# A change to a kernel

A Trainium2 kernel in Tile for eight cores. Each change is traced through the code before it is run; then its result is given, and at the end why.

## The inputs

From the reference program:

~~~python
kernel_name = 'mk_recurrent_d1_jaxref_r8_34bced'
_drawn_inputs = setup_float32
def setup_float32(seed: int=0):
    np.random.seed(seed)
    _w = jnp.asarray
    def _L0_attn_setup():
        import jax, jax.numpy as jnp
        import numpy as np
        HIDDEN = 256
        KEY = 256
        EPS = 1e-05
        key = jax.random.key(0)
        k1, k2, k3 = jax.random.split(key, 3)
        B, S = (4, 256)
        x = jax.random.normal(k1, (B, S, HIDDEN), dtype=jnp.float32)
        bq = 1.0 / np.sqrt(HIDDEN)
        qkv = jax.random.uniform(k2, (HIDDEN, KEY * 3), minval=-bq, maxval=bq, dtype=jnp.float32)
        bo = 1.0 / np.sqrt(KEY)
        o_proj = jax.random.uniform(k3, (KEY, HIDDEN), minval=-bo, maxval=bo, dtype=jnp.float32)
        gamma = jnp.ones((HIDDEN,), dtype=jnp.float32)
        beta = jnp.zeros((HIDDEN,), dtype=jnp.float32)
        return {'x': x, 'qkv': qkv, 'o_proj': o_proj, 'gamma': gamma, 'beta': beta}
    _L0_attn_in = _L0_attn_setup()
    def _L0_ffn_setup():
        import jax, jax.numpy as jnp
        import numpy as np
        B, S, H = (2, 64, 256)
        E, I, K = (64, 176, 6)
        NS = 2
        SH_I = I * NS
        key = jax.random.key(0)
        ks = jax.random.split(key, 6)
        s = 0.02
        return {'hidden_states': jax.random.normal(ks[0], (B, S, H), jnp.float32), 'gate_w': jax.random.normal(ks[1], (E, H), jnp.float32) * s, 'experts_w1': jax.random.normal(ks[2], (E, I, H), jnp.float32) * s, 'experts_w2': jax.random.normal(ks[3], (E, H, I), jnp.float32) * s, 'shared_gate_up': jax.random.normal(ks[4], (2 * SH_I, H), jnp.float32) * s, 'shared_down': jax.random.normal(ks[5], (H, SH_I), jnp.float32) * s}
    _L0_ffn_in = _L0_ffn_setup()
    _d = {'L0_attn_x': _L0_attn_in['x'], 'L0_attn_qkv': _L0_attn_in['qkv'], 'L0_attn_o_proj': _L0_attn_in['o_proj'], 'L0_attn_gamma': _L0_attn_in['gamma'], 'L0_attn_beta': _L0_attn_in['beta'], 'L0_ffn_gate_w': _L0_ffn_in['gate_w'], 'L0_ffn_experts_w1': _L0_ffn_in['experts_w1'], 'L0_ffn_experts_w2': _L0_ffn_in['experts_w2'], 'L0_ffn_shared_gate_up': _L0_ffn_in['shared_gate_up'], 'L0_ffn_shared_down': _L0_ffn_in['shared_down']}
    _x0 = _d['L0_attn_x']
    _d['L0_attn_x'] = jax.random.normal(jax.random.fold_in(jax.random.key(0), 1), (8, 256, 256), dtype=_x0.dtype)
    del _x0
    return _d
def setup_float32(seed=0):
    import zlib
    import numpy as np
    out = dict(_drawn_inputs(seed))
    spreads = {'L0_attn_gamma': (1.0, 0.6), 'L0_attn_beta': (0.0, 0.8)}
    factors = {'L0_attn_qkv': 8.0,
     'L0_attn_o_proj': 8.0,
     'L0_ffn_gate_w': 6.305,
     'L0_ffn_experts_w1': 5.911,
     'L0_ffn_experts_w2': 5.885,
     'L0_ffn_shared_gate_up': 5.643,
     'L0_ffn_shared_down': 5.642}
    for name, (base, spread) in spreads.items():
        noise = np.random.default_rng([zlib.crc32(name.encode()), seed]).standard_normal(out[name].shape)
        drawn = base * np.exp(spread * noise) if base else spread * noise
        out[name] = jnp.asarray(drawn.astype(out[name].dtype))
    for name, factor in factors.items():
        out[name] = (out[name] * factor).astype(out[name].dtype)
    return out
def setup_inputs():
    return {k: jnp.asarray(v).astype(jnp.bfloat16) for k, v in setup_float32(0).items()}
~~~

## The kernel

This version passes the check below.

~~~python
import concourse.bass as bass
import concourse.tile as tile
from concourse import mybir
from concourse.libnrt import PhysicalAddress, get_dma_mask_from_physical, logical_to_physical_core_id
from concourse.masks import make_identity
ET = mybir.EngineType
ALU = mybir.AluOpType
AF = mybir.ActivationFunctionType
AX = mybir.AxisListType
def input_shard_spec():
    eight = ("core_a", "core_b", "hbm")
    return {
        "L0_attn_x": (eight, None, None),
    }
def kernel(tc, ins, outs):
    nc = tc.nc
    f32 = mybir.dt.float32
    bf = mybir.dt.bfloat16
    x = ins["L0_attn_x"]
    w1 = ins["L0_ffn_experts_w1"]
    w2 = ins["L0_ffn_experts_w2"]
    sgu = ins["L0_ffn_shared_gate_up"]
    sdn = ins["L0_ffn_shared_down"]
    out = outs[0]
    G = [list(range(8))]
    EPS = 1e-5
    NT = 11
    from contextlib import ExitStack
    C = 48
    NG = C // 16
    with ExitStack() as es:
        sb = es.enter_context(tc.sbuf_pool(name="sb", bufs=1))
        wk = es.enter_context(tc.sbuf_pool(name="wk", bufs=3))
        ps_a = es.enter_context(tc.psum_pool(name="ps_a", bufs=1))
        ps_m = es.enter_context(tc.psum_pool(name="ps_m", bufs=6))
        def bank(shape, dt):
            return ps_m.tile(shape, dt, name="pm")
        xr = [sb.tile([128, 8, C, 2], bf, name=f"xr{j}") for j in range(8)]
        yr = [sb.tile([128, 2, NG, 256], bf, name=f"yr{t}") for t in range(4)]
        oall = [[sb.tile([128, 4, 256], bf, name=f"oall{a}{g}") for g in range(2)] for a in range(2)]
        xo = sb.tile([128, 2, 256], bf, name="xo")
        w1s = sb.tile([128, NT, 256], bf, name="w1s")
        w2s = sb.tile([128, 8, 2, 176], bf, name="w2s")
        w2t = sb.tile([128, 4, 2, 2, 64], bf, name="w2t")
        nc.vector.memset(w2t[:, :, :, :, 48:64], 0.0)
        qkv = sb.tile([128, 2, 768], bf, name="qkv")
        wo = sb.tile([128, 2, 256], bf, name="wo")
        gts = sb.tile([64, 256], bf, name="gts")
        gam = sb.tile([128, 2], bf, name="gam")
        bet = sb.tile([128, 2], bf, name="bet")
        sgs = sb.tile([128, 6, 256], bf, name="sgs")
        sds = sb.tile([128, 2, 352], bf, name="sds")
        nc.sync.dma_start(out=xo[:], in_=x[0].rearrange("(a p) h -> p a h", p=128))
        nc.scalar.dma_start(out=gts[:], in_=ins["L0_ffn_gate_w"][:, :])
        pid = nc.sync.partition_id()
        w1f = w1[bass.ds(pid * 8, 8), :, :].flatten_outer_dims()
        nc.sync.dma_start(out=w1s[:], in_=w1f.rearrange("(m p) h -> p m h", p=128))
        nc.scalar.dma_start(out=gam[:], in_=ins["L0_attn_gamma"].rearrange("(a p) -> p a", p=128))
        nc.scalar.dma_start(out=bet[:], in_=ins["L0_attn_beta"].rearrange("(a p) -> p a", p=128))
        nc.sync.dma_start(out=qkv[:], in_=ins["L0_attn_qkv"][:, :].rearrange("(a p) n -> p a n", p=128))
        nc.sync.dma_start(out=w2s[:], in_=w2[bass.ds(pid * 8, 8), :, :].rearrange("e (p q) i -> p e q i", q=2))
        w2p = w2[bass.ds(pid * 8, 8), :, 128:176].rearrange("(t u) (p q) i -> u q p t i", u=2, q=2)
        for u in range(2):
            for q in range(2):
                nc.sync.dma_start(out=w2t[:, :, q, u, 0:48], in_=w2p[u, q])
        for g in range(2):
            nc.sync.dma_start(
                out=sgs[:, 3 * g : 3 * g + 2], in_=sgu[352 * g : 352 * g + 256, :].rearrange("(m p) h -> p m h", p=128)
            )
            nc.sync.dma_start(out=sgs[0:96, 3 * g + 2], in_=sgu[352 * g + 256 : 352 * g + 352, :])
        nc.sync.dma_start(out=sds[:], in_=sdn[:, :].rearrange("(a p) i -> p a i", p=128))
        nc.sync.dma_start(out=wo[:], in_=ins["L0_attn_o_proj"][:, :].rearrange("(a p) n -> p a n", p=128))
        nc.scalar.preload_act_table(AF.Silu)
        nones = sb.tile([128, 128], bf, name="nones")
        nc.vector.memset(nones[:], -1.0)
        acc = [ps_a.tile([128, 256], f32, name=f"acc{a}") for a in range(2)]
        def warm(n):
            for _ in range(n):
                nc.tensor.matmul(acc[0][:, 0:128], lhsT=nones[:], rhs=nones[:], start=True, stop=True)
        warm(17)
        idb = sb.tile([128, 128], bf, name="idb")
        make_identity(nc, idb[:])
        idf = sb.tile([128, 128], f32, name="idf")
        make_identity(nc, idf[:])
        ones = sb.tile([128, 128], bf, name="ones")
        nc.gpsimd.memset(ones[:], 1.0)
        tri = sb.tile([128, 128], bf, name="tri")
        nc.gpsimd.affine_select(
            out=tri[:], in_=ones[:], pattern=[[1, 128]], compare_op=ALU.is_gt, fill=0.0, base=0, channel_multiplier=-1
        )
        low = sb.tile([128, 128], bf, name="low")
        nc.gpsimd.affine_select(
            out=low[:], in_=ones[:], pattern=[[-1, 128]], compare_op=ALU.is_gt, fill=0.0, base=0, channel_multiplier=1
        )
        dup = sb.tile([128, 64], bf, name="dup")
        nc.gpsimd.tensor_tensor(out=dup[:], in0=idb[:, 0:64], in1=idb[:, 64:128], op=ALU.add)
        i32 = mybir.dt.int32
        kv32 = sb.tile([128, 256], i32, name="kv32")
        nc.gpsimd.iota(kv32[0:64], pattern=[[-1, 256]], base=256, channel_multiplier=0)
        nc.gpsimd.iota(kv32[64:128], pattern=[[-128, 2], [1, 128]], base=129, channel_multiplier=0)
        keyv = sb.tile([128, 256], bf, name="keyv")
        mask = sb.tile([128, 2, 2, 64], bf, name="mask")
        xTi = sb.tile([128, 768, 2], bf, name="xTi")
        nc.vector.memset(xTi[:, 0:256], 0.0)
        nc.vector.memset(xTi[:, 512:768], 0.0)
        xTb = xTi[:, 256:512].rearrange("p t h -> p h t")
        lrep = sb.tile([128, NG, 8, 16], bf, name="lrep")
        nc.vector.memset(lrep[:], 0.0)
        cv32 = sb.tile([128, NG], i32, name="cv32")
        nc.gpsimd.iota(cv32[:], pattern=[[64, NG]], base=8, channel_multiplier=1)
        chi = sb.tile([128, 3], f32, name="chi")
        for q in range(2):
            nc.gpsimd.memset(chi[64 * q : 64 * q + 64, 0:1], -8.0 * q)
            nc.gpsimd.memset(chi[64 * q : 64 * q + 64, 1:2], 1.0 - 2 * q)
            nc.gpsimd.memset(chi[64 * q : 64 * q + 64, 2:3], 2 * q - 1.0)
        cc = es.enter_context(
            tc.collective(
                replica_groups=G,
                shared_outs=[t[:] for t in xr] + [t[:] for t in yr] + [t[:] for ts in oall for t in ts],
                sems=14,
            )
        )
        sem = cc.sems
        es.enter_context(tc.manual_schedule(engines={ET.PE, ET.Activation, ET.DVE, ET.Pool}))
        w1T = sb.tile([128, 2, NT * 128 + 16], bf, name="w1T")
        nc.vector.memset(w1T[:, :, NT * 128 :], 0.0)
        w2T = sb.tile([128, 8, 256], bf, name="w2T")
        w2Tt = sb.tile([128, 4, 256], bf, name="w2Tt")
        sgT = sb.tile([128, 2, 704], bf, name="sgT")
        sdT = sb.tile([128, 3, 256], bf, name="sdT")
        def w1_pe(m0, hhs=(0, 1), p=None):
            k = min(4, NT - m0)
            p = p or bank([128, 2, 4, 128], bf)
            for hh in hhs:
                for m in range(k):
                    nc.tensor.transpose(p[:, hh, m], w1s[:, m0 + m, 128 * hh : 128 * hh + 128], idb[:])
            return m0, k, p
        def w1_ev(mkp, copy):
            m0, k, p = mkp
            copy(out=w1T[:, :, 128 * m0 : 128 * (m0 + k)].rearrange("p a (m i) -> p a m i", i=128), in_=p[:, :, 0:k])
        def w2_go(j, copy):
            p = bank([128, 4, 256], bf)
            for e in range(4):
                for q in range(2):
                    nc.tensor.transpose(p[:, e, 128 * q : 128 * q + 128], w2s[:, j + e, q, 0:128], idb[:])
            copy(out=w2T[:, j : j + 4], in_=p[:])
        def w2_tail(copy):
            p = bank([128, 4, 256], bf)
            for t in range(4):
                for q in range(2):
                    nc.tensor.transpose(p[:, t, 128 * q : 128 * q + 128], w2t[:, t, q].rearrange("p u i -> p (u i)"), idb[:])
            copy(out=w2Tt[:], in_=p[:])
        gT = sb.tile([128, 2, 64], bf, name="gT")
        gs = sb.tile([128, 64], f32, name="gs")
        cv = sb.tile([128, NG + 2], f32, name="cv")
        sel = sb.tile([128, 8, 16, 8], bf, name="sel")
        xn = sb.tile([128, 2, 256], f32, name="xn")
        xnb = sb.tile([128, 2, 256], bf, name="xnb")
        xn2 = sb.tile([128, 2, 256], f32, name="xn2")
        xoT = sb.tile([128, 2, 256], bf, name="xoT")
        mhalf = sb.tile([128, 2, 2], f32, name="mhalf")
        nc.vector.memset(mhalf[:], -0.5)
        mv = sb.tile([128, 2, 2], f32, name="mv")
        rr = sb.tile([128, 8, 2], f32, name="rr")
        m8 = sb.tile([128, 2, 8], f32, name="m8")
        nm = sb.tile([128, 2, 4], f32, name="nm")
        lg = sb.tile([128, 2, 64], f32, name="lg")
        th = sb.tile([128, 2, 64], f32, name="th")
        dn = sb.tile([128, 2, 64], f32, name="dn")
        em = sb.tile([128, 2, 64], f32, name="em")
        pc = sb.tile([128, 2, 128], bf, name="pc")
        posm = pc[:, :, 0:64]
        cb = pc[:, :, 64:128]
        pcT = sb.tile([128, 256], bf, name="pcT")
        key = sb.tile([128, 256], bf, name="key")
        lst = sb.tile([128, C // 2], bf, name="lst")
        idx = sb.tile([128, 8, 8, NG], mybir.dt.uint16, name="idx")
        px = bank([128, 2, 256], bf)
        for a in range(2):
            for hh in range(2):
                nc.tensor.transpose(px[:, hh, 128 * a : 128 * a + 128], xo[:, a, 128 * hh : 128 * hh + 128], idb[:])
        nc.scalar.copy(out=xoT[:], in_=px[:])
        warm(4)
        pg = bank([128, 2, 64], bf)
        for hh in range(2):
            nc.tensor.transpose(pg[:, hh], gts[:, 128 * hh : 128 * hh + 128], idb[0:64, 0:64])
        nc.scalar.copy(
            out=gT[:].rearrange("p h (j r) -> p h j r", r=8), in_=pg[:].rearrange("p h (r j) -> p h j r", j=8)
        )
        pgs = bank([128, 64], f32)
        for hh in range(2):
            nc.tensor.matmul(pgs[:], lhsT=ones[:], rhs=gT[:, hh], start=hh == 0, stop=hh == 1)
        nc.scalar.copy(out=gs[:], in_=pgs[:])
        for a in range(2):
            st = wk.tile([128, 6], f32, name="st")
            nc.vector.bn_stats(out=st[:], in_=xo[:, a])
            nc.vector.bn_aggr(out=mv[:, a], in_=st[:])
        nc.vector.tensor_scalar(out=rr[:, 6], in0=mv[:, :, 1], scalar1=EPS, scalar2=None, op0=ALU.add)
        nc.vector.tensor_scalar(out=rr[:, 7], in0=mv[:, :, 1], scalar1=1.0 + EPS, scalar2=EPS * EPS, op0=ALU.mult, op1=ALU.add)
        nc.vector.tensor_scalar(out=rr[:, 4], in0=mv[:, :, 0], scalar1=-1.0, scalar2=None, op0=ALU.mult)
        nc.gpsimd.tensor_tensor(out=rr[:, 0:2], in0=rr[:, 6:8], in1=mhalf[:], op=ALU.pow)
        nc.gpsimd.tensor_tensor(out=rr[:, 2], in0=rr[:, 4], in1=rr[:, 1], op=ALU.mult)
        nc.gpsimd.tensor_tensor(out=rr[:, 5], in0=rr[:, 4], in1=rr[:, 0], op=ALU.mult)
        nc.vector.tensor_copy(out=keyv[:], in_=kv32[:])
        g32 = sb.tile([128, 4], f32, name="g32")
        cmask = sb.tile([128, 256], f32, name="cmask")
        nc.gpsimd.tensor_copy(
            out=sel[:], in_=dup[:].rearrange("p (j r) -> p j r", r=8).unsqueeze(2).to_broadcast([128, 8, 16, 8])
        )
        pls = []
        for a in range(2):
            pl = bank([128, 64], f32)
            for hh in range(2):
                nc.tensor.matmul(pl[:], lhsT=xoT[:, hh, 128 * a : 128 * a + 128], rhs=gT[:, hh], start=hh == 0, stop=hh == 1)
            pls.append(pl)
        for a in range(2):
            nc.vector.scalar_tensor_tensor(
                out=lg[:, a], in0=gs[:], scalar=rr[:, 4, a : a + 1], in1=pls[a][:], op0=ALU.mult, op1=ALU.add
            )
        warm(10)
        for a in range(2):
            nc.vector.max(out=m8[:, a], in_=lg[:, a])
        maskf = mask[:].rearrange("p s q e -> p (s q) e")
        for a in range(2):
            nc.vector.tensor_scalar(
                out=maskf[:, 1:3] if a else maskf[:, 0:4:3], in0=lg[:, a].unsqueeze(1).to_broadcast([128, 2, 64]), scalar1=m8[:, a, 5:6], scalar2=None, op0=ALU.is_ge
            )
        nc.gpsimd.tensor_copy(out=g32[:, 0:2], in_=gam[:])
        nc.gpsimd.tensor_copy(out=g32[:, 2:4], in_=bet[:])
        nc.gpsimd.memset(cmask[:], 0.0)
        nc.gpsimd.affine_select(
            out=cmask[:], in_=cmask[:], pattern=[[-1, 256]], compare_op=ALU.is_ge, fill=-1e30, base=128, channel_multiplier=1
        )
        pk = bank([128, 2, 128], bf)
        for a in range(2):
            nc.tensor.transpose(pk[:, a], mask[:, a].rearrange("p q e -> p (q e)"), idb[:])
        warm(12)
        def keys(a):
            h = slice(128 * a, 128 * a + 128)
            nc.vector.tensor_tensor(out=key[:, h], in0=pk[:, a], in1=keyv[:, h], op=ALU.mult)
        keys(0)
        tiny = [
            lambda: keys(1),
            lambda: nc.vector.tensor_scalar(out=rr[:, 6], in0=rr[:, 0], scalar1=0.5, scalar2=None, op0=ALU.mult),
            lambda: nc.vector.scalar_tensor_tensor(
                out=nm[:, :, 0], in0=m8[:, :, 0], scalar=-1.0, in1=rr[:, 6], op0=ALU.mult, op1=ALU.mult
            ),
        ]
        for n in range(NG):
            o = lst[:, 8 * n : 8 * n + 8]
            k = key[:, 0:128] if n < 2 else key[:]
            nc.vector.max(out=o, in_=k)
            if tiny:
                tiny.pop(0)()
            if n < NG - 1:
                nc.vector.match_replace(out=k, in_to_replace=o, in_values=k, imm_value=0.0)
        def lists():
            for q, (m, d) in enumerate(((-2.0, 514.0), (2.0, 0.0))):
                nc.vector.tensor_scalar(
                    out=lrep[64 * q : 64 * q + 64, :, :, 8 * q : 8 * q + 8],
                    in0=lst[64 * q : 64 * q + 64].rearrange("p (g l) -> p g l", l=8).unsqueeze(2).to_broadcast([64, NG, 8, 8]),
                    scalar1=m, scalar2=d, op0=ALU.mult, op1=ALU.add,
                )
        def lists_t():
            p = bank([128, NG, 64], f32)
            for g in range(NG):
                nc.tensor.matmul(p[:, g], lhsT=lrep[:, g].rearrange("p k l -> p (k l)"), rhs=dup[:], start=True, stop=True)
            nc.vector.tensor_copy(out=idx[:].rearrange("p j r g -> p g (j r)"), in_=p[:])
            nc.vector.tensor_scalar(out=cv32[:], in0=cv32[:], scalar1=3, scalar2=None, op0=ALU.logical_shift_right)
            nc.vector.tensor_scalar(out=cv[:, 0:NG], in0=cv32[:], scalar1=chi[:, 0:1], scalar2=None, op0=ALU.add)
            nc.vector.tensor_scalar(out=cv[:, NG : NG + 2], in0=chi[:, 1:3], scalar1=cv[:, 2:3], scalar2=None, op0=ALU.mult)
        sl = sb.tile([128, 2, 2, 64], f32, name="sl")
        mo = sb.tile([128, 3, 64], f32, name="mo")
        def positions():
            pp = [t[:, c : c + 128].rearrange("p (a e) -> p a e", a=2) for t, c in ((acc[0], 0), (acc[0], 128), (acc[1], 0))]
            m = (mask[:, 0, 0], mask[:, 1, 0])
            for a in range(2):
                nc.tensor.matmul(pp[0][:, a], lhsT=(tri, low)[a][:], rhs=m[a], start=True, stop=True)
                nc.tensor.matmul(pp[1][:, a], lhsT=ones[:], rhs=m[a], start=True, stop=True)
                nc.tensor.matmul(pp[2][:, a], lhsT=ones[:], rhs=m[1 - a], start=True, stop=True)
            nc.vector.tensor_scalar(out=mo[:, 0:2], in0=pp[2], scalar1=16.0, scalar2=None, op0=ALU.max)
            nc.vector.scalar_tensor_tensor(out=sl[:, 1], in0=pp[1], scalar=1.0, in1=mo[:, 0:2], op0=ALU.add, op1=ALU.add)
            nc.vector.scalar_tensor_tensor(
                out=sl[:, 0], in0=pp[0], scalar=C // 2 - 0.5, in1=sl[:, 1], op0=ALU.is_gt, op1=ALU.mult
            )
            nc.vector.scalar_tensor_tensor(out=sl[:, 1], in0=pp[0], scalar=1.0, in1=sl[:, 0], op0=ALU.add, op1=ALU.subtract)
            nc.vector.tensor_tensor(out=posm, in0=sl[:, 1], in1=mask[:, :, 0], op=ALU.mult)
        def tanhs():
            for a in range(2):
                nc.scalar.activation(out=th[:, a], in_=lg[:, a], func=AF.Tanh, scale=rr[:, 6, a : a + 1], bias=nm[:, a, 0:1])
        def weights0():
            nc.vector.tensor_scalar(out=dn[:], in0=th[:], scalar1=-1.0, scalar2=1.0, op0=ALU.mult, op1=ALU.add)
            nc.vector.reciprocal(out=dn[:], in_=dn[:])
        def weights1():
            nc.vector.scalar_tensor_tensor(out=th[:], in0=th[:], scalar=1.0, in1=dn[:], op0=ALU.add, op1=ALU.mult)
            for a in range(2):
                nc.vector.scalar_tensor_tensor(
                    out=em[:, a], in0=th[:, a], scalar=1.0, in1=mask[:, a, 0], op0=ALU.mult, op1=ALU.mult, accum_out=nm[:, a, 1:2]
                )
        def weights2():
            nc.vector.reciprocal(out=nm[:, :, 2], in_=nm[:, :, 1])
            for a in range(2):
                nc.vector.tensor_scalar(out=cb[:, a], in0=em[:, a], scalar1=nm[:, a, 2:3], scalar2=None, op0=ALU.mult)
        def weights3():
            p = bank([128, 2, 128], bf)
            for a in range(2):
                nc.tensor.transpose(p[:, a], pc[:, a], idb[:])
            nc.scalar.copy(out=pcT[:], in_=p[:].rearrange("p a t -> p (a t)"))
        f32r = mybir.dt.float32r
        xa = sb.tile([128, 2, 256], f32r, name="xa")
        qkvr = sb.tile([128, 2, 768], f32r, name="qkvr")
        qk = sb.tile([128, 2, 2, 256], f32r, name="qk")
        v = sb.tile([128, 2, 256], bf, name="v")
        pr = sb.tile([128, 2, 256], bf, name="pr")
        rs = sb.tile([128, 2], f32, name="rs")
        ri = sb.tile([128, 2], f32, name="ri")
        pT = sb.tile([128, 2, 256], bf, name="pT")
        oT = sb.tile([128, 2, 256], bf, name="oT")
        sa = sb.tile([128, 2, 256], bf, name="sa")
        def attn_x0():
            for a in range(2):
                nc.scalar.activation(
                    out=xn2[:, a], in_=xo[:, a], func=AF.Identity, scale=rr[:, 1, a : a + 1], bias=rr[:, 2, a : a + 1]
                )
        def xn_32():
            for a in range(2):
                nc.gpsimd.tensor_scalar(
                    out=xn[:, a], in0=xo[:, a], scalar1=rr[:, 0, a : a + 1], scalar2=rr[:, 5, a : a + 1], op0=ALU.mult, op1=ALU.add
                )
        def attn_x1():
            for hh in range(2):
                pt = bank([128, 256], f32)
                for a in range(2):
                    nc.tensor.transpose(pt[:, 128 * a : 128 * a + 128], xn2[:, a, 128 * hh : 128 * hh + 128], idf[:])
                nc.scalar.activation(
                    out=xa[:, hh], in_=pt[:], func=AF.Identity, scale=g32[:, hh : hh + 1], bias=g32[:, 2 + hh : 3 + hh]
                )
        def attn_x2():
            for hh in range(2):
                nc.gpsimd.tensor_copy(out=qkvr[:, hh], in_=qkv[:, hh])
        def attn_qk(j):
            p = bank([128, 2, 256], f32)
            for kt in range(2):
                for hh in range(2):
                    c0 = 256 * j + 128 * kt
                    nc.tensor.matmul(p[:, kt], lhsT=qkvr[:, hh, c0 : c0 + 128], rhs=xa[:, hh], start=hh == 0, stop=hh == 1)
            nc.scalar.copy(out=qk[:, j], in_=p[:])
        def attn_v():
            p = bank([128, 2, 256], f32)
            for a in range(2):
                for hh in range(2):
                    nc.tensor.matmul(
                        p[:, a], lhsT=xa[:, hh, 128 * a : 128 * a + 128], rhs=qkvr[:, hh, 512:768], start=hh == 0, stop=hh == 1
                    )
            nc.scalar.copy(out=v[:], in_=p[:])
        def attn_s():
            for a in range(2):
                n = 128 * (a + 1)
                p = bank([128, 256], f32)
                for kt in range(2):
                    nc.tensor.matmul(
                        p[:, 0:n], lhsT=qk[:, 0, kt, 128 * a : 128 * a + 128], rhs=qk[:, 1, kt, 0:n], start=kt == 0, stop=kt == 1
                    )
                sc = sb.tile([128, 256], f32, name=f"sc{a}")
                mx = sb.tile([128, 2], f32, name=f"mx{a}")
                nc.vector.tensor_tensor(out=sc[:, 0:n], in0=p[:, 0:n], in1=cmask[:, 256 - n : 256], op=ALU.add)
                sc_.append((sc, mx))
        def attn_m():
            for a, (sc, mx) in enumerate(sc_):
                n = 128 * (a + 1)
                nc.vector.tensor_reduce(out=mx[:, 0:1], in_=sc[:, 0:n], axis=AX.X, op=ALU.max)
                nc.vector.tensor_scalar(out=mx[:, 1:2], in0=mx[:, 0:1], scalar1=-0.0625, scalar2=None, op0=ALU.mult)
        def attn_e():
            for a, (sc, mx) in enumerate(sc_):
                n = 128 * (a + 1)
                nc.scalar.activation(
                    out=pr[:, a, 0:n], in_=sc[:, 0:n], func=AF.Exp, bias=mx[:, 1:2], scale=0.0625, accum_out=rs[:, a : a + 1]
                )
        def attn_p():
            pq = bank([128, 2, 2, 128], bf)
            for a in range(2):
                for b in range(a + 1):
                    nc.tensor.transpose(pq[:, a, b], pr[:, a, 128 * b : 128 * b + 128], idb[:])
            for a in range(2):
                nc.scalar.copy(out=pT[:, 0 : a + 1, 128 * a : 128 * a + 128], in_=pq[:, a, 0 : a + 1])
        def attn_o():
            p = bank([128, 2, 256], f32)
            for kt in range(2):
                for a in range(2):
                    for b in range(a + 1):
                        nc.tensor.matmul(
                            p[:, kt, 128 * a : 128 * a + 128],
                            lhsT=v[:, b, 128 * kt : 128 * kt + 128],
                            rhs=pT[:, b, 128 * a : 128 * a + 128],
                            start=b == 0,
                            stop=b == a,
                        )
            dcopy(out=oT[:], in_=p[:])
        def attn_w(a):
            p = bank([128, 256], f32)
            for kt in range(2):
                nc.tensor.matmul(p[:], lhsT=oT[:, kt, 128 * a : 128 * a + 128], rhs=wo[:, kt], start=kt == 0, stop=kt == 1)
            return p
        def attn_f(p, a):
            nc.vector.scalar_tensor_tensor(
                out=sa[:, a], in0=p[:], scalar=ri[:, a : a + 1], in1=xn[:, a], op0=ALU.mult, op1=ALU.add
            )
        hsT = sb.tile([128, 3, 256], bf, name="hsT")
        def shared_tp(g):
            p = bank([128, 2, 352], bf)
            for hh in range(2):
                for m in range(3):
                    n = 128 if m < 2 else 96
                    nc.tensor.transpose(p[:, hh, 128 * m : 128 * m + n], sgs[0:n, 3 * g + m, 128 * hh : 128 * hh + 128], idb[0:n, 0:n])
            return p
        def shared_te(g, p, copy):
            copy(out=sgT[:, :, 352 * g : 352 * g + 352], in_=p[:])
        def shared_t(g, copy):
            shared_te(g, shared_tp(g), copy)
        def shared_td():
            p = bank([128, 3, 256], bf)
            for m in range(3):
                n = 128 if m < 2 else 96
                for hh in range(2):
                    nc.tensor.transpose(p[0:n, m, 128 * hh : 128 * hh + 128], sds[:, hh, 128 * m : 128 * m + n], idb[:])
            return p
        def shared_te2(p, copy):
            for o, i in ((sdT[:, 0:2], p[:, 0:2]), (sdT[0:96, 2:3], p[0:96, 2:3])):
                copy(
                    out=o.rearrange("p m (q h) -> p m q h", q=2), in_=i.rearrange("p m (h q) -> p m q h", q=2)
                )
        sps, sgs_ = {}, {}
        def shared_p(m):
            n = 128 if m < 2 else 96
            p = bank([128, 2, 256], f32)
            for g in range(2):
                for hh in range(2):
                    c0 = 352 * g + 128 * m
                    nc.tensor.matmul(p[0:n, g], lhsT=sgT[:, hh, c0 : c0 + n], rhs=xTb[:, hh], start=hh == 0, stop=hh == 1)
            sps[m] = p
        def shared_s(m, both=True):
            n = 128 if m < 2 else 96
            sgs_[m] = wk.tile([128, 256], f32, name="sg")
            nc.scalar.activation(out=sgs_[m][0:n], in_=sps[m][0:n, 0], func=AF.Silu)
            if both:
                shared_h(m)
        def shared_h(m):
            n = 128 if m < 2 else 96
            nc.vector.tensor_tensor(out=hsT[0:n, m], in0=sgs_[m][0:n], in1=sps[m][0:n, 1], op=ALU.mult)
        def shared_d(a, stop=False):
            for m in range(3):
                n = 128 if m < 2 else 96
                nc.tensor.matmul(
                    acc[a][:], lhsT=hsT[0:n, m, 128 * a : 128 * a + 128], rhs=sdT[0:n, m], start=False, stop=stop and m == 2
                )
        swT = []
        hds, hdt, pds = {}, {}, {}
        def dispatch(j):
            xs = wk.tile([128, 8 * C, 2], bf, name="xs")
            nc.gpsimd.indirect_copy(
                out=xs[:], data=xTi[:, 255:513], idxs=idx[:, j].rearrange("p r g -> p (r g)"), i_know_this_is_slow=True
            )
            inc = cc.remote_dma_broadcast_einops(
                xr[j][:].rearrange("p r c h -> p r (c h)"),
                xs[:].rearrange("p (r c) h -> p r (c h)", r=8),
                remote_sem=sem[j],
                rearrange="R p S f -> S p R f",
            )
            return inc
        def turn(t):
            ps = [bank([128, 2, 256], f32) for _ in range(2)]
            for u in range(2):
                for s in range(2):
                    h = slice(64 * s, 64 * s + 64)
                    nc.tensor.matmul(
                        ps[s][:, u], lhsT=sel[h, 2 * t + u].rearrange("p c r -> p (c r)"), rhs=pcT[h], start=True, stop=True
                    )
            return ps
        def turn_e(ps, copies):
            w = wk.tile([128, 2, 2, 256], bf, name="cbr", bufs=4)
            for s in range(2):
                copies[s](out=w[:, s], in_=ps[s][:])
            return w
        def turn_c(w):
            turn_c0(w)
            turn_c1(w)
        def turn_c0(w):
            o = wk.tile([128, NG, 2, 256], bf, name="swT", bufs=4)
            swT.append(o)
            for g in range(2):
                nc.vector.tensor_scalar(out=o[:, g], in0=w[:, 0], scalar1=cv[:, g : g + 1], scalar2=None, op0=ALU.is_equal)
        def turn_c1(w):
            o = swT[-1]
            for a in range(2):
                h = slice(128 * a, 128 * a + 128)
                nc.vector.tensor_scalar(
                    out=o[:, 2, :, h], in0=w[:, 0, :, h], scalar1=cv[:, NG + a : NG + a + 1], scalar2=None, op0=ALU.is_equal
                )
        def turn_w(t, w, pool=False):
            o = swT[t]
            n = 2 if pool else NG
            if pool:
                nc.gpsimd.tensor_tensor(out=o[:, 2], in0=o[:, 2], in1=w[:, 1], op=ALU.mult)
            nc.vector.tensor_tensor(
                out=o[:, 0:n], in0=o[:, 0:n], in1=w[:, 1].unsqueeze(1).to_broadcast([128, n, 2, 256]), op=ALU.mult
            )
        def up_main(j):
            p = bank([128, 8, C], f32)
            for hh in range(2):
                c0 = 176 * j
                nc.tensor.matmul(p[:], lhsT=w1T[:, hh, c0 : c0 + 128], rhs=xr[j][:, :, :, hh], start=hh == 0, stop=hh == 1)
            hd = wk.tile([128, NG, 8, 16], bf, name="hd", bufs=4)
            nc.scalar.activation(
                out=hd[:].rearrange("p g r c -> p r g c"), in_=p[:].rearrange("p r (g c) -> p r g c", c=16), func=AF.Silu
            )
            hds[j] = hd
        def up_tail(t):
            p = bank([128, 8, C], f32)
            for hh in range(2):
                for u in range(2):
                    j = 2 * t + u
                    c0 = 176 * j + 128
                    nc.tensor.matmul(
                        p[64 * u : 64 * u + 64], lhsT=w1T[:, hh, c0 : c0 + 64], rhs=xr[j][:, :, :, hh], start=hh == 0, stop=hh == 1
                    )
            hd = wk.tile([128, NG, 8, 16], bf, name="hdt", bufs=2)
            nc.scalar.activation(
                out=hd[:].rearrange("p g r c -> p r g c"), in_=p[:].rearrange("p r (g c) -> p r g c", c=16), func=AF.Silu
            )
            hdt[t] = hd
        def down_out(t, u, g):
            return pds[t][u][:, g] if g < 2 else acc[u][:]
        def down_main(t):
            pds[t] = [bank([128, 2, 256], f32) for _ in range(2)]
            for u, g in ((0, 0), (0, 1), (1, 0), (1, 1), (0, 2), (1, 2)):
                nc.tensor.matmul(
                    down_out(t, u, g),
                    lhsT=hds[2 * t + u][:, g].rearrange("p r c -> p (r c)"),
                    rhs=w2T[:, 2 * t + u],
                    start=g != 1,
                    stop=False,
                )
        def down_tail(t):
            for g in range(NG):
                for u in range(2):
                    h = slice(64 * u, 64 * u + 48)
                    nc.tensor.matmul(
                        down_out(t, u, g),
                        lhsT=hdt[t][h, g].rearrange("p r c -> p (r c)"),
                        rhs=w2Tt[h, t],
                        start=False,
                        stop=g > 0,
                    )
        def send(t):
            ys = wk.tile([128, 2, NG, 256], bf, name="ys", bufs=2)
            dcopy(out=ys[:, 0, 2], in_=acc[0][:])
            acopy(out=ys[:, 1, 2], in_=acc[1][:])
            acopy(out=ys[:, 0, 0:2], in_=pds[t][0][:])
            dcopy(out=ys[:, 1, 0:2], in_=pds[t][1][:])
            inc = cc.remote_dma_broadcast_einops(
                yr[t][:].rearrange("p u g h -> p (u g h)"),
                ys[:].rearrange("p u g h -> p (u g h)"),
                remote_sem=sem[8 + t // 2],
                rearrange="R (S c) f -> S (c R) f",
            )
            if t % 2:
                cc.wait_inc(sem[8 + t // 2], 2 * inc, acquire=[yr[t - 1][:], yr[t][:]])
        def combine(j):
            for g in range(2):
                for a in range(2):
                    h = slice(64 * a, 64 * a + 64)
                    nc.tensor.matmul(
                        acc[a][:], lhsT=swT[j // 2][h, g, j % 2, 128 * a : 128 * a + 128], rhs=yr[j // 2][h, j % 2, g], start=j + g == 0, stop=False
                    )
        def combine_rest(j, a, stop=False):
            nc.tensor.matmul(
                acc[a][:], lhsT=swT[j // 2][:, 2, j % 2, 128 * a : 128 * a + 128], rhs=yr[j // 2][:, j % 2, 2], start=False, stop=stop
            )
        cnt = sb.tile([128, 66], mybir.dt.int32, name="cnt")
        ovc = sb.tile([128, 2, 64], f32, name="ovc")
        def count():
            nc.vector.tensor_tensor(
                out=mo[:, 2].rearrange("p (r j) -> p j r", j=8),
                in0=mo[:, 0].rearrange("p (j r) -> p j r", r=8),
                in1=mo[:, 1].rearrange("p (j r) -> p j r", r=8),
                op=ALU.add,
            )
            nc.vector.tensor_copy(out=cnt[:, 0:64], in_=mo[:, 2])
            nc.vector.tensor_reduce(out=cnt[:, 64:65], in_=mo[:, 2], axis=AX.X, op=ALU.max)
        def overflow():
            with tc.If(most > C):
                for a in range(2):
                    nc.vector.scalar_tensor_tensor(
                        out=ovc[:, a].rearrange("p (r j) -> p j r", j=8),
                        in0=posm[:, a].rearrange("p (j r) -> p j r", r=8),
                        scalar=-(C // 2 + 0.5),
                        in1=cb[:, a].rearrange("p (j r) -> p j r", r=8),
                        op0=ALU.is_lt,
                        op1=ALU.mult,
                    )
                ov = sb.tile([128, 2, 256], f32, name="ov")
                nc.vector.memset(ov[:], 0.0)
                w1x = sb.tile([88, 2, 256], bf, name="w1x")
                w2x = sb.tile([128, 2, 176], bf, name="w2x")
                w1y = sb.tile([128, 2, 2, 88], bf, name="w1y")
                w2y = sb.tile([88, 2, 256], bf, name="w2y")
                hx = sb.tile([88, 2, 256], bf, name="hx")
                with tc.For_i(0, 64, 1) as e:
                    here = nc.values_load(cnt[0:1, bass.ds(e, 1)], min_val=0, max_val=256)
                    with tc.If(here > C):
                        nc.sync.dma_start(out=w1x[:], in_=w1[bass.ds(e, 1), :, :].rearrange("o (m i) h -> i (o m) h", m=2))
                        nc.sync.dma_start(out=w2x[:], in_=w2[bass.ds(e, 1), :, :].rearrange("o (p q) i -> p (o q) i", q=2))
                        p = bank([128, 2, 2, 88], bf)
                        for hh in range(2):
                            for mi in range(2):
                                nc.tensor.transpose(p[:, hh, mi], w1x[:, mi, 128 * hh : 128 * hh + 128], idb[0:88, 0:88])
                        nc.vector.tensor_copy(out=w1y[:], in_=p[:])
                        p = bank([88, 2, 256], bf)
                        for mi in range(2):
                            for q in range(2):
                                nc.tensor.transpose(p[:, mi, 128 * q : 128 * q + 128], w2x[:, q, 88 * mi : 88 * mi + 88], idb[:])
                        nc.vector.tensor_copy(out=w2y[:], in_=p[:])
                        p = bank([88, 2, 256], f32)
                        for mi in range(2):
                            for hh in range(2):
                                nc.tensor.matmul(p[:, mi], lhsT=w1y[:, hh, mi], rhs=xTb[:, hh], start=hh == 0, stop=hh == 1)
                        nc.scalar.activation(out=hx[:], in_=p[:], func=AF.Silu)
                        p = bank([128, 2, 256], f32)
                        for a in range(2):
                            for mi in range(2):
                                nc.tensor.matmul(
                                    p[:, a], lhsT=hx[:, mi, 128 * a : 128 * a + 128], rhs=w2y[:, mi], start=mi == 0, stop=mi == 1
                                )
                        for a in range(2):
                            nc.vector.scalar_tensor_tensor(
                                out=ov[:, a], in0=p[:, a], scalar=ovc[:, a, bass.ds(e, 1)], in1=ov[:, a], op0=ALU.mult, op1=ALU.add
                            )
                ovb = sb.tile([128, 2, 2, 256], bf, name="ovb")
                nc.vector.tensor_copy(out=ovb[:, 0], in_=ov[:])
                nc.vector.tensor_tensor(out=ovb[:, 1], in0=ov[:], in1=ovb[:, 0], op=ALU.subtract)
                for a in range(2):
                    for s in range(2):
                        nc.tensor.matmul(acc[a][:], lhsT=idb[:], rhs=ovb[:, s, a], start=False, stop=False)
        dcopy, acopy = nc.vector.tensor_copy, nc.scalar.copy
        sc_ = []
        attn_x0()
        for a in range(2):
            nc.scalar.activation(out=xnb[:, a], in_=xo[:, a], func=AF.Identity, scale=rr[:, 0, a : a + 1], bias=rr[:, 5, a : a + 1])
        attn_x1()
        warm(10)
        attn_x2()
        px = bank([128, 2, 256], bf)
        for a in range(2):
            for hh in range(2):
                nc.tensor.transpose(px[:, hh, 128 * a : 128 * a + 128], xnb[:, a, 128 * hh : 128 * hh + 128], idb[:])
        nc.scalar.copy(out=xTb, in_=px[:])
        g0 = w1_pe(0)
        lists()
        g4 = w1_pe(4, (0,))
        tanhs()
        w1_ev(g0, nc.scalar.copy)
        lists_t()
        g4 = w1_pe(4, (1,), g4[2])
        for j in range(8):
            cc.wait_inc(sem[j], dispatch(j), acquire=[xr[j][:]])
        w1_ev(g4, nc.vector.tensor_copy)
        weights0()
        attn_qk(0)
        attn_qk(1)
        w2_go(0, acopy)
        w2_tail(dcopy)
        shared_t(0, acopy)
        g8 = w1_pe(8)
        w1_ev(g8, dcopy)
        positions()
        t1 = shared_tp(1)
        up_main(0)
        shared_te(1, t1, acopy)
        attn_s()
        attn_v()
        weights1()
        weights2()
        up_main(1)
        up_tail(0)
        attn_m()
        up_main(2)
        down_main(0)
        weights3()
        up_main(3)
        up_tail(1)
        down_tail(0)
        cp = turn(0)
        send(0)
        cw0 = turn_e(cp, (acopy, acopy))
        w2_go(4, dcopy)
        up_main(4)
        down_main(1)
        turn_c(cw0)
        turn_w(0, cw0)
        count()
        up_main(5)
        up_tail(2)
        down_tail(1)
        cp = turn(1)
        send(1)
        cw1 = turn_e(cp, (acopy, acopy))
        turn_c(cw1)
        turn_w(1, cw1)
        up_main(6)
        down_main(2)
        most = nc.values_load(cnt[0:1, 64:65], min_val=0, max_val=256)
        up_main(7)
        up_tail(3)
        down_tail(2)
        cp = turn(2)
        send(2)
        cw2 = turn_e(cp, (acopy, acopy))
        down_main(3)
        down_tail(3)
        cp = turn(3)
        turn_c0(cw2)
        send(3)
        xn_32()
        turn_c1(cw2)
        turn_w(2, cw2, True)
        attn_e()
        cw3 = turn_e(cp, (dcopy, acopy))
        turn_c(cw3)
        turn_w(3, cw3, True)
        for m in range(3):
            shared_p(m)
        for j in range(5):
            combine(j)
        attn_p()
        nc.scalar.preload_act_table(AF.Silu)
        for j in range(5):
            combine_rest(j, 0)
        attn_o()
        ptd = shared_td()
        for m in range(3):
            shared_s(m)
        shared_te2(ptd, acopy)
        for j in range(5, 8):
            combine(j)
        overflow()
        for j in range(5, 8):
            combine_rest(j, 0)
        nc.vector.reciprocal(out=ri[:], in_=rs[:])
        po = attn_w(0)
        attn_f(po, 0)
        shared_d(0, stop=True)
        po = attn_w(1)
        for j in range(8):
            combine_rest(j, 1)
        shared_d(1, stop=True)
        obs = []
        for a in range(2):
            gg = wk.tile([128, 256], bf, name="gg", bufs=2)
            ob = wk.tile([128, 256], bf, name="ob", bufs=2)
            nc.scalar.activation(
                out=gg[:].rearrange("p (h q) -> p q h", q=2), in_=acc[a][:].rearrange("p (q h) -> p q h", q=2), func=AF.Silu
            )
            nc.vector.tensor_tensor(out=gg[:], in0=gg[:], in1=sa[:, a], op=ALU.mult)
            nc.vector.tensor_tensor(out=ob[:], in0=gg[:], in1=xo[:, a], op=ALU.add)
            if a == 0:
                attn_f(po, 1)
            obs.append(ob)
        def phys(arm, r):
            return logical_to_physical_core_id(arm.logical - arm.logical % 8 + r, arm.node_id_4)
        order = ((0, 0), (0, 1), (1, 0), (1, 1))
        for arm in tc.SwitchCoreId([ET.Pool], n=128):
            r = arm.logical % 8
            tgt = phys(arm, 0)
            pa = PhysicalAddress.from_phys(tgt, node_id=arm.node_id_4)
            mask_ = get_dma_mask_from_physical(int(arm) % 128, tgt)
            for a in range(2):
                cc.remote_dma(
                    oall[a][r // 4][:, r % 4, :], obs[a][:], remote_sem=sem[10 + 2 * a + r // 4], pid=pa.pnc, routing_id=pa.rid, dma_engine_mask=mask_
                )
            if r == 0:
                for a, g in order:
                    n = sum(bin(get_dma_mask_from_physical(phys(arm, 4 * g + q), tgt)).count("1") for q in range(4))
                    cc.wait_inc(sem[10 + 2 * a + g], n, acquire=[oall[a][g][:]])
        with tc.If(pid == 0):
            for a, g in order:
                nc.sync.dma_start(
                    out=out[4 * g : 4 * g + 4, 128 * a : 128 * a + 128, :].rearrange("r t h -> t r h"), in_=oall[a][g][:]
                )
~~~

## The check

Each version is built for the chip and then run in the instruction-level simulator with its race detector on. The run must end, and the outputs must be finite and agree with the reference within bounds. A version can fail by a data race, a semaphore race, a deadlock, NaN or inf, wrong values, a read of memory that it has not written, or a refusal by the build. The simulator fills memory that was never written with NaN and refuses most reads of bytes that still belong to an earlier tile. Tile gives a tile its slot at its first write; tiles of one tag take their slots in the order in which the code first writes them, while other ready work may be reordered; a deadlock over slots is found when the kernel is built.

## Change 1, to the kernel above

~~~diff
--- before.py
+++ after.py
@@ -384,18 +384,19 @@
             for a in range(2):
                 nc.scalar.copy(out=pT[:, 0 : a + 1, 128 * a : 128 * a + 128], in_=pq[:, a, 0 : a + 1])
         def attn_o():
-            p = bank([128, 2, 256], f32)
+            p = bank([128, 512], f32)
             for kt in range(2):
                 for a in range(2):
                     for b in range(a + 1):
                         nc.tensor.matmul(
-                            p[:, kt, 128 * a : 128 * a + 128],
+                            p[:, 256 * kt + 128 * a : 256 * kt + 128 * a + 128],
                             lhsT=v[:, b, 128 * kt : 128 * kt + 128],
                             rhs=pT[:, b, 128 * a : 128 * a + 128],
                             start=b == 0,
                             stop=b == a,
                         )
-            dcopy(out=oT[:], in_=p[:])
+            dcopy(out=oT[:], in_=p[:].rearrange("p (k t) -> p k t", k=2))
+            return p
         def attn_w(a):
             p = bank([128, 256], f32)
             for kt in range(2):
@@ -482,13 +483,14 @@
                 copies[s](out=w[:, s], in_=ps[s][:])
             return w
         def turn_c(w):
-            turn_c0(w)
+            turn_c0(w, 0)
+            turn_c0(w, 1)
             turn_c1(w)
-        def turn_c0(w):
-            o = wk.tile([128, NG, 2, 256], bf, name="swT", bufs=4)
-            swT.append(o)
-            for g in range(2):
-                nc.vector.tensor_scalar(out=o[:, g], in0=w[:, 0], scalar1=cv[:, g : g + 1], scalar2=None, op0=ALU.is_equal)
+        def turn_c0(w, g):
+            if g == 0:
+                swT.append(wk.tile([128, NG, 2, 256], bf, name="swT", bufs=4))
+            o = swT[-1]
+            nc.vector.tensor_scalar(out=o[:, g], in0=w[:, 0], scalar1=cv[:, g : g + 1], scalar2=None, op0=ALU.is_equal)
         def turn_c1(w):
             o = swT[-1]
             for a in range(2):
@@ -587,7 +589,7 @@
             )
             nc.vector.tensor_copy(out=cnt[:, 0:64], in_=mo[:, 2])
             nc.vector.tensor_reduce(out=cnt[:, 64:65], in_=mo[:, 2], axis=AX.X, op=ALU.max)
-        def overflow():
+        def overflow(p):
             with tc.If(most > C):
                 for a in range(2):
                     nc.vector.scalar_tensor_tensor(
@@ -610,30 +612,36 @@
                     with tc.If(here > C):
                         nc.sync.dma_start(out=w1x[:], in_=w1[bass.ds(e, 1), :, :].rearrange("o (m i) h -> i (o m) h", m=2))
                         nc.sync.dma_start(out=w2x[:], in_=w2[bass.ds(e, 1), :, :].rearrange("o (p q) i -> p (o q) i", q=2))
-                        p = bank([128, 2, 2, 88], bf)
+                        v4 = p[:, 0:352].rearrange("p (a b i) -> p a b i", a=2, b=2)
+                        v2 = p[:].rearrange("p (a h) -> p a h", a=2)
                         for hh in range(2):
                             for mi in range(2):
-                                nc.tensor.transpose(p[:, hh, mi], w1x[:, mi, 128 * hh : 128 * hh + 128], idb[0:88, 0:88])
-                        nc.vector.tensor_copy(out=w1y[:], in_=p[:])
-                        p = bank([88, 2, 256], bf)
+                                nc.tensor.matmul(
+                                    v4[:, hh, mi], lhsT=w1x[:, mi, 128 * hh : 128 * hh + 128], rhs=idb[0:88, 0:88], start=True, stop=True
+                                )
+                        nc.vector.tensor_copy(out=w1y[:], in_=v4)
                         for mi in range(2):
                             for q in range(2):
-                                nc.tensor.transpose(p[:, mi, 128 * q : 128 * q + 128], w2x[:, q, 88 * mi : 88 * mi + 88], idb[:])
-                        nc.vector.tensor_copy(out=w2y[:], in_=p[:])
-                        p = bank([88, 2, 256], f32)
+                                nc.tensor.matmul(
+                                    v2[0:88, mi, 128 * q : 128 * q + 128],
+                                    lhsT=w2x[:, q, 88 * mi : 88 * mi + 88],
+                                    rhs=idb[:],
+                                    start=True,
+                                    stop=True,
+                                )
+                        nc.vector.tensor_copy(out=w2y[:], in_=v2[0:88])
                         for mi in range(2):
                             for hh in range(2):
-                                nc.tensor.matmul(p[:, mi], lhsT=w1y[:, hh, mi], rhs=xTb[:, hh], start=hh == 0, stop=hh == 1)
-                        nc.scalar.activation(out=hx[:], in_=p[:], func=AF.Silu)
-                        p = bank([128, 2, 256], f32)
+                                nc.tensor.matmul(v2[0:88, mi], lhsT=w1y[:, hh, mi], rhs=xTb[:, hh], start=hh == 0, stop=hh == 1)
+                        nc.scalar.activation(out=hx[:], in_=v2[0:88], func=AF.Silu)
                         for a in range(2):
                             for mi in range(2):
                                 nc.tensor.matmul(
-                                    p[:, a], lhsT=hx[:, mi, 128 * a : 128 * a + 128], rhs=w2y[:, mi], start=mi == 0, stop=mi == 1
+                                    v2[:, a], lhsT=hx[:, mi, 128 * a : 128 * a + 128], rhs=w2y[:, mi], start=mi == 0, stop=mi == 1
                                 )
                         for a in range(2):
                             nc.vector.scalar_tensor_tensor(
-                                out=ov[:, a], in0=p[:, a], scalar=ovc[:, a, bass.ds(e, 1)], in1=ov[:, a], op0=ALU.mult, op1=ALU.add
+                                out=ov[:, a], in0=v2[:, a], scalar=ovc[:, a, bass.ds(e, 1)], in1=ov[:, a], op0=ALU.mult, op1=ALU.add
                             )
                 ovb = sb.tile([128, 2, 2, 256], bf, name="ovb")
                 nc.vector.tensor_copy(out=ovb[:, 0], in_=ov[:])
@@ -718,9 +726,10 @@
         down_main(3)
         down_tail(3)
         cp = turn(3)
-        turn_c0(cw2)
+        turn_c0(cw2, 0)
         send(3)
         xn_32()
+        turn_c0(cw2, 1)
         turn_c1(cw2)
         turn_w(2, cw2, True)
         attn_e()
@@ -735,14 +744,16 @@
         nc.scalar.preload_act_table(AF.Silu)
         for j in range(5):
             combine_rest(j, 0)
-        attn_o()
+        po = attn_o()
         ptd = shared_td()
         for m in range(3):
-            shared_s(m)
+            shared_s(m, False)
         shared_te2(ptd, acopy)
         for j in range(5, 8):
             combine(j)
-        overflow()
+        overflow(po)
+        for m in range(3):
+            shared_h(m)
         for j in range(5, 8):
             combine_rest(j, 0)
         nc.vector.reciprocal(out=ri[:], in_=rs[:])
~~~

### Trace

1. Hunks in order.
 - `attn_o`: the "pm" bank becomes `[128, 512]` f32; columns are written as `256 * kt + 128 * a`; the copy views it `k=2`; the tile is returned.
 - `turn_c`/`turn_c0`: one call per `g`; the "swT" tile is made at `g == 0`.
 - `overflow(p)`: four in-loop "pm" banks disappear; views `v4` and `v2` of the passed tile replace them; PE transposes become matmuls against `idb`.
 - Main sequence, turn 2: `turn_c0(cw2, 0)` before `send(3)`, `turn_c0(cw2, 1)` after `xn_32()`.
 - Main sequence, tail: `po = attn_o()`, `shared_s(m, False)`, `overflow(po)`, then `shared_h(m)` three times.

2. `attn_o` shapes. 512 f32 is 2048 bytes, exactly one bank. First trip kt=0, a=0, b=0 writes columns 0:128 with start and stop both true. Then a=1 writes 128:256 with b=0 start and b=1 stop. The last, kt=1, a=1, writes 384:512. These are the same bytes as the former `p[:, kt, 128*a : ...]`. Each group finishes before the next start clears the bank's written bits, so no partial sum is lost. The view "p (k t) -> p k t" with k=2 is [128, 2, 256], matching `oT`. Same values.

3. Does the split `turn_c0` reach the right tile? For turns 0, 1 and 3, `turn_c` calls g=0 (append), g=1 (`swT[-1]`), then `turn_c1` (`swT[-1]`): one tile each. For turn 2, g=0 appends swT[2]; `send(3)` and `xn_32()` touch no "swT"; g=1 and `turn_c1(cw2)` still find swT[2], because swT[3] is appended only in `turn_c(cw3)` further down. `turn_w(2, cw2, True)` reads o[:, 2] on Pool and o[:, 0:2] on DVE after all three slices have been written. Four appends against `bufs=4`: no slot is reused. Source w of turn 2 is in "cbr", also four buffers, so cw3 does not evict it.

4. Could the moved compare stall DVE behind `send(3)`? The DVE items in `send(3)` are the copies of `acc[0]` and `pds[3][1]`, which depend on `down_main(3)`/`down_tail(3)`, issued earlier on PE. The engine on which `cc.wait_inc` sits is not shown. The moved compare signals nothing that the incoming `yr[3]` data needs: `swT[2]` is first used on PE by `combine(4)`, while the send reads `ys`. No cycle arises from moving it.

5. Slot accounting for "pm", six slots. From `shared_p` on, the allocations are sps0, sps1, sps2, pq, attn_o's p, ptd, attn_w(0), attn_w(1). Held longer now: sps0..2, until `shared_h`, and p, until `overflow` ends.
 - At ptd's first write, sps0..2 and p are live; pq's last readers are the two ACT copies in `attn_p`, ahead of everything later on ACT. So four live plus ptd gives five, and six if pq is still draining. That fits.
 - The earlier owners of those slots are cp of turns 2 and 3 and pds[3], evacuated in `turn_e` and `send(3)`, all before `shared_p` in code.
 - attn_w(0) is the seventh. If rotation gives it sps0's slot, it needs `shared_h(0)` on DVE, which stands before `reciprocal` and `attn_f(po, 0)`. `shared_h(0)` needs only `sgs_[0]` from ACT and `sps[0]` from PE, both older.
 - attn_w(1) likewise needs at most sps1's slot, freed by `shared_h(1)`.
 No PE instruction waits on DVE work that in turn waits on a later PE instruction. The former version made four banks inside the loop; they are gone, so pressure there falls.

6. `shared_s` deferral and "sg". The pool `wk` has `bufs=3`, and three sg tiles (m = 0, 1, 2) are now live together until `shared_h`. The third fits exactly and no fourth is made. With `both=False`, ACT writes sgs_[m] and DVE reads it later under the same dictionary key. `hsT[0:n, m]` is written by the three `shared_h` calls before `shared_d(0, stop=True)` and `shared_d(1, stop=True)`; for m=2 both use 96 partitions. Nothing inside `overflow` reads `hsT`. ACT's read of half 0 and DVE's read of half 1 of one sps bank already depend on each other through `sgs_[m]`.

7. Overflow, first transposition. w1x is [88, 2, 256]; lhsT `w1x[:, mi, 128*hh:...]` is K=88, M=128; rhs `idb[0:88, 0:88]` is K=88, N=88. A matmul computes lhsT.T @ rhs, hence [128, 88]. v4 is `p[:, 0:352]` split 2x2x88 = 352, so each slice is [128, 88]. Both operands are bf16 and the output fp32 in PSUM, which the Trainium skill's PSUM page allows for TensorE. One product by 1.0 and zeros otherwise keep each value exact, and the DVE copy back to bf16 loses nothing. `w1y` [128, 2, 2, 88] matches v4.

8. Second transposition. lhsT `w2x[:, q, 88*mi:...]` is K=128, M=88; rhs idb is [128, 128]; the output `v2[0:88, mi, 128q:...]` is [88, 128]. Four writes fill all 512 columns of partitions 0..87, and the copy reads just those into `w2y` [88, 2, 256]. The stale columns 352:512 left by attention are overwritten before that read.

9. Third and fourth uses. `v2[0:88, mi]` accumulates hh=0 (start) then hh=1 (stop), mi=0 before mi=1; the start for mi=1 clears bits over the bank but mi=0 is complete and its data stays, as the PSUM page states for the zero region. The fourth writes `v2[:, a]` on 128 partitions; its first matmul per a carries start, so unevenly set bits in the last quadrant do not add stale data. `ovc` and `ov` use is unchanged.

10. Is the shared bank ordered between stages? Stage 2 on PE overwrites what DVE is copying to `w1y`; stage 3 overwrites what DVE copies to `w2y`; stage 4 overwrites what ACT reads into `hx`. All are accesses to one tile, so write-after-read edges follow from its access history; stages 3 and 4 additionally need w1y/w2y/hx. Between loop trips e=0, e=1 and e=63, `For_i` ends with a drain and all-engine barrier, so e+1's matmul cannot meet the DVE read of trip e. At entry, the `oT` copy is an earlier reader of the same tile. `acc[a]` groups left open by `combine` sit in separate `ps_a` banks, so the starts in p's bank do not clear their bits.

11. New names: `po` is bound by `attn_o`, passed, then rebound by `attn_w(0)` only after `overflow(po)`. If the `If` is skipped, p is merely released later and `shared_h` needs nothing from the block.

12. Weighing: no fault followed from any step. The riskiest new access is PE rewriting the one bank p inside `overflow` while DVE or ACT still reads the former stage; dependency tracking on the single tile and the loop's barrier close it. The next risk is the three late-released sps banks, closed by `shared_h` standing before `attn_f(po, 0)` on DVE. The forecast is that the version passes.

Verdict before the run: it passes the check (chance of passing: 88 in 100).

### Result

The version passed the check.

## Why change 1 passed

A near version deadlocked:

~~~text
concourse.bass_interp.DeadlockException: Deadlock detected!
Tile pm_906 (needed by I-867, BassTileConditionalBlock from kernel.py::592) is waiting for a slot of tag 'pm' (without tag= or offset=, a tile's tag is its name) of pool 'ps_m' (bufs=6); only 3 of that tag's slots are held (by pm_785, pm_790, pm_795), but this control-flow block can't start until as many are free as its body uses.
If the tiles on a line above must be live at the same time, raise bufs= for their tag or give some of them another tag.
Core 0, ins I-938, InstTensorTensor from kernel.py::449 deadlocked waiting for instruction I-867, BassTileConditionalBlock from kernel.py::592 to start in instruction I-938
[cut]
~~~

From that version to this one:

~~~diff
--- before.py
+++ after.py
@@ -385,10 +385,10 @@
                 nc.scalar.copy(out=pT[:, 0 : a + 1, 128 * a : 128 * a + 128], in_=pq[:, a, 0 : a + 1])
         def attn_o():
-            p = bank([128, 2, 256], f32)
+            p = bank([128, 512], f32)
             for kt in range(2):
                 for a in range(2):
                     for b in range(a + 1):
                         nc.tensor.matmul(
-                            p[:, kt, 128 * a : 128 * a + 128],
+                            p[:, 256 * kt + 128 * a : 256 * kt + 128 * a + 128],
                             lhsT=v[:, b, 128 * kt : 128 * kt + 128],
                             rhs=pT[:, b, 128 * a : 128 * a + 128],
@@ -396,5 +396,6 @@
                             stop=b == a,
                         )
-            dcopy(out=oT[:], in_=p[:])
+            dcopy(out=oT[:], in_=p[:].rearrange("p (k t) -> p k t", k=2))
+            return p
         def attn_w(a):
             p = bank([128, 256], f32)
@@ -589,5 +590,5 @@
             nc.vector.tensor_copy(out=cnt[:, 0:64], in_=mo[:, 2])
             nc.vector.tensor_reduce(out=cnt[:, 64:65], in_=mo[:, 2], axis=AX.X, op=ALU.max)
-        def overflow():
+        def overflow(p):
             with tc.If(most > C):
                 for a in range(2):
@@ -612,28 +613,34 @@
                         nc.sync.dma_start(out=w1x[:], in_=w1[bass.ds(e, 1), :, :].rearrange("o (m i) h -> i (o m) h", m=2))
                         nc.sync.dma_start(out=w2x[:], in_=w2[bass.ds(e, 1), :, :].rearrange("o (p q) i -> p (o q) i", q=2))
-                        p = bank([128, 2, 2, 88], bf)
+                        v4 = p[:, 0:352].rearrange("p (a b i) -> p a b i", a=2, b=2)
+                        v2 = p[:].rearrange("p (a h) -> p a h", a=2)
                         for hh in range(2):
                             for mi in range(2):
-                                nc.tensor.transpose(p[:, hh, mi], w1x[:, mi, 128 * hh : 128 * hh + 128], idb[0:88, 0:88])
-                        nc.vector.tensor_copy(out=w1y[:], in_=p[:])
-                        p = bank([88, 2, 256], bf)
+                                nc.tensor.matmul(
+                                    v4[:, hh, mi], lhsT=w1x[:, mi, 128 * hh : 128 * hh + 128], rhs=idb[0:88, 0:88], start=True, stop=True
+                                )
+                        nc.vector.tensor_copy(out=w1y[:], in_=v4)
                         for mi in range(2):
                             for q in range(2):
-                                nc.tensor.transpose(p[:, mi, 128 * q : 128 * q + 128], w2x[:, q, 88 * mi : 88 * mi + 88], idb[:])
-                        nc.vector.tensor_copy(out=w2y[:], in_=p[:])
-                        p = bank([88, 2, 256], f32)
+                                nc.tensor.matmul(
+                                    v2[0:88, mi, 128 * q : 128 * q + 128],
+                                    lhsT=w2x[:, q, 88 * mi : 88 * mi + 88],
+                                    rhs=idb[:],
+                                    start=True,
+                                    stop=True,
+                                )
+                        nc.vector.tensor_copy(out=w2y[:], in_=v2[0:88])
                         for mi in range(2):
                             for hh in range(2):
-                                nc.tensor.matmul(p[:, mi], lhsT=w1y[:, hh, mi], rhs=xTb[:, hh], start=hh == 0, stop=hh == 1)
-                        nc.scalar.activation(out=hx[:], in_=p[:], func=AF.Silu)
-                        p = bank([128, 2, 256], f32)
+                                nc.tensor.matmul(v2[0:88, mi], lhsT=w1y[:, hh, mi], rhs=xTb[:, hh], start=hh == 0, stop=hh == 1)
+                        nc.scalar.activation(out=hx[:], in_=v2[0:88], func=AF.Silu)
                         for a in range(2):
                             for mi in range(2):
                                 nc.tensor.matmul(
-                                    p[:, a], lhsT=hx[:, mi, 128 * a : 128 * a + 128], rhs=w2y[:, mi], start=mi == 0, stop=mi == 1
+                                    v2[:, a], lhsT=hx[:, mi, 128 * a : 128 * a + 128], rhs=w2y[:, mi], start=mi == 0, stop=mi == 1
                                 )
                         for a in range(2):
                             nc.vector.scalar_tensor_tensor(
-                                out=ov[:, a], in0=p[:, a], scalar=ovc[:, a, bass.ds(e, 1)], in1=ov[:, a], op0=ALU.mult, op1=ALU.add
+                                out=ov[:, a], in0=v2[:, a], scalar=ovc[:, a, bass.ds(e, 1)], in1=ov[:, a], op0=ALU.mult, op1=ALU.add
                             )
                 ovb = sb.tile([128, 2, 2, 256], bf, name="ovb")
@@ -738,5 +745,5 @@
         for j in range(5):
             combine_rest(j, 0)
-        attn_o()
+        po = attn_o()
         ptd = shared_td()
         for m in range(3):
@@ -745,5 +752,5 @@
         for j in range(5, 8):
             combine(j)
-        overflow()
+        overflow(po)
         for m in range(3):
             shared_h(m)
~~~

Deferring `shared_h(m)` behind `overflow(po)` is the place where it could break. Each `shared_p` bank is read last by `shared_h`, so three of the six "pm" slots stay held across the `tc.If(most > C)` block.

The near version kept four `bank(...)` calls in that block's body. The message gives the rule: a control-flow block "can't start until as many are free as its body uses", and "only 3 of that tag's slots are held", leaving 6 - 3 = 3 free. The body makes four, so one was missing. The three holders are the `sps` banks, the only "pm" tiles made before the block whose last reader stands after it. I-938, an `InstTensorTensor` from `kernel.py::449`, is the `nc.vector.tensor_tensor` of a `shared_h`; it waits for I-867 to start, and I-867 waits for slots that only the `shared_h` calls release.

Here the body allocates no "pm" tile. It works in `v4` and `v2`, views of the bank that `po = attn_o()` already owns, and matmuls of bf16 operands against `idb`, with fp32 output, replace the transposes with bf16 output. The block needs no free slot, so it can start with the three banks and `p` held.

In the kernel before the change, `shared_s(m)` called `shared_h` ahead of `overflow()`, releasing the banks before the four were needed.

On a chip. No chip run of this version is shown, and a pass in the simulator leaves that open.

The trace in hindsight. The forecast was right, but the decisive slot rule was missed. Step 5 came nearest with "they are gone, so pressure there falls". Steps 7 to 10 soundly close the reuse of one bank.

Step 5 is false in "needs only `sgs_[0]` from ACT and `sps[0]` from PE": the near version's message shows a TensorTensor of `shared_h` also waiting for the block to start. Step 11's "`shared_h` needs nothing from the block" holds for data but not for this order. Step 12 therefore closes the `sps` risk by a line, `attn_f(po, 0)`, that does not decide it; the body without `bank` does.

Step 4 left the engine of `cc.wait_inc` open: by default it only declares a count and holds no engine. The pass settles the slots; whether `most > C` held in the run is not shown, so the arithmetic of steps 7 to 9 may not have been run.

To carry over. When the last reader of a PSUM tile is moved behind a conditional block whose body uses no more tiles of the tag than `bufs`, count the tag's slots held at the block's start against all the slots its body allocates, since the block starts only when that many are free.
